# A change to a kernel

A Trainium2 kernel in raw Bass for eight cores. Each change is traced through the code before it is run; then its result is given, and at the end why.

## The inputs

From the reference program:

~~~python
kernel_name = 'mk_seq_postln_d1_jaxref_1024_d3841e'
def setup_inputs(seed: int = 0):
    np.random.seed(seed)
    _w = jnp.asarray
    def _L0_attn_setup():
        import jax, jax.numpy as jnp
        import numpy as np
        import math
        B, T, C = (2, 2048, 1024)
        H = 16
        D = C // H
        def alibi_slopes(n_heads):
            start = 2.0 ** (-2.0 ** (-(math.log2(n_heads) - 3)))
            return jnp.asarray([start * start ** i for i in range(n_heads)], dtype=jnp.float32)
        key = jax.random.key(seed)
        ks = jax.random.split(key, 6)
        x = jax.random.normal(ks[0], (B, T, C), dtype=jnp.float32)
        W_attn = jax.random.normal(ks[1], (C, 3 * C), dtype=jnp.float32) * 0.02
        b_attn = jnp.zeros((3 * C,), dtype=jnp.float32)
        W_proj = jax.random.normal(ks[2], (C, C), dtype=jnp.float32) * 0.02
        b_proj = jnp.zeros((C,), dtype=jnp.float32)
        temperature = jnp.ones((1,), dtype=jnp.float32) * 2.0
        return {'x': x, 'W_attn': W_attn, 'b_attn': b_attn, 'W_proj': W_proj, 'b_proj': b_proj, 'temperature': temperature}
    _L0_attn_in = _L0_attn_setup()
    def _L0_ffn_setup():
        import jax, jax.numpy as jnp
        import numpy as np
        D_IN, D_HID = (1024, 4096)
        def _ternary(key, shape):
            return jax.random.randint(key, shape, -1, 2).astype(jnp.float32)
        def _tlin(x, w, s):
            return jnp.einsum('bsi,oi->bso', x, w) * s
        key = jax.random.key(seed)
        ks = jax.random.split(key, 12)
        inv = lambda fan: 1.0 / np.sqrt(fan).astype(np.float32)
        return {'x': jax.random.normal(ks[0], (4, 2048, D_IN), dtype=jnp.float32), 'w1_w': _ternary(ks[1], (D_HID, D_IN)), 'w1_s': jax.random.uniform(ks[2], (D_HID,), dtype=jnp.float32) * inv(D_IN), 'w2_w': _ternary(ks[3], (D_HID, D_IN)), 'w2_s': jax.random.uniform(ks[4], (D_HID,), dtype=jnp.float32) * inv(D_IN), 'h1_w': _ternary(ks[5], (D_HID, D_HID)), 'h1_s': jax.random.uniform(ks[6], (D_HID,), dtype=jnp.float32) * inv(D_HID), 'h2_w': _ternary(ks[7], (D_HID, D_HID)), 'h2_s': jax.random.uniform(ks[8], (D_HID,), dtype=jnp.float32) * inv(D_HID), 'w3_w': _ternary(ks[9], (D_IN, D_HID)), 'w3_s': jax.random.uniform(ks[10], (D_IN,), dtype=jnp.float32) * inv(D_HID)}
    _L0_ffn_in = _L0_ffn_setup()
    _d = {
        "L0_attn_x": _L0_attn_in["x"],
        "L0_attn_W_attn": _L0_attn_in["W_attn"],
        "L0_attn_b_attn": _L0_attn_in["b_attn"],
        "L0_attn_W_proj": _L0_attn_in["W_proj"],
        "L0_attn_b_proj": _L0_attn_in["b_proj"],
        "L0_attn_temperature": _L0_attn_in["temperature"],
        "L0_ffn_w1_w": _L0_ffn_in["w1_w"],
        "L0_ffn_w1_s": _L0_ffn_in["w1_s"],
        "L0_ffn_w2_w": _L0_ffn_in["w2_w"],
        "L0_ffn_w2_s": _L0_ffn_in["w2_s"],
        "L0_ffn_h1_w": _L0_ffn_in["h1_w"],
        "L0_ffn_h1_s": _L0_ffn_in["h1_s"],
        "L0_ffn_h2_w": _L0_ffn_in["h2_w"],
        "L0_ffn_h2_s": _L0_ffn_in["h2_s"],
        "L0_ffn_w3_w": _L0_ffn_in["w3_w"],
        "L0_ffn_w3_s": _L0_ffn_in["w3_s"],
    }
    _x0 = _d["L0_attn_x"]
    _d["L0_attn_x"] = jax.random.normal(jax.random.fold_in(jax.random.key(seed), 1), (4, 4096, 1024), dtype=_x0.dtype)
    del _x0
    return _d
~~~

## The kernel

This version passes the check below. Parts that the changes do not touch are left out, as marked.

~~~python
import math
import contextlib
import numpy as np
import ml_dtypes
import concourse.bass as bass
import concourse.mybir as mybir
from concourse.bass_utils import run_bass_kernel_spmd
F32 = mybir.dt.float32
BF16 = mybir.dt.bfloat16
AX = mybir.AxisListType
ALU = mybir.AluOpType
ACT = mybir.ActivationFunctionType
bf16 = ml_dtypes.bfloat16
B, T, C, H, D, HID = 4, 4096, 1024, 16, 64, 4096
NT = 2048
SUBS = ([0, 3, 4, 7, 8, 11, 12, 15], [1, 2, 5, 6, 9, 10, 13, 14])
NEG = -1.0e20
NSLOT = 4
NPT = 3
NST = 8
# ... lines 21 to 23 left out
P2 = []
for _J in range(4):
    P2 += [(_J, kt, 2, 0, 512) for kt in range(0, 8 * _J + 4, 2)]
    P2 += [(_J, 8 * _J + 4, 4, 256, 256)]
NR = len(P2)
assert len(P1) == 2 * NR
P2_END = [sum(p[0] <= J for p in P2) for J in range(4)]
# ... lines 31 to 36 stand in the diff
    WSLOTS += [("h", _p, k) for k in range(128)]
    WSLOTS += [("w3", _p, k) for k in range(16)]
WIDX = {w: n for n, w in enumerate(WSLOTS)}
WVAL, _tot = [], [0] * NW
for _n, _w in enumerate(WSLOTS):
    _tot[_n % NW] += 32 if _w[0] == "w12" else 16
    WVAL.append(_tot[_n % NW])
class Local:
    def __init__(self, sem):
        self.sem, self.n = sem, 0
    def inc(self, ins):
        self.n += 1
        ins.then_inc(self.sem, 1)
        return self.n
def _build():
    nc = bass.Bass("TRN2", target_bir_lowering=False)
    def inp(name, shape, dtype=F32):
        return nc.dram_tensor(name, list(shape), dtype, kind="ExternalInput")
    def scratch(name, shape, dtype):
        return nc.dram_tensor(name, list(shape), dtype, kind="Internal")
    xT_p = inp("xT_p", [C, T])
    x_own = inp("x_own", [NT, C])
    W_attn = inp("W_attn", [C, 3 * C])
# ... lines 60 to 66 left out
    h2T = inp("h2T", [HID, HID])
    w3T = inp("w3T", [HID, C])
    w3s = inp("w3s", [C])
    scales_in = inp("scales_in", [128, 4, 32])
    bqk_in = inp("bqk_in", [128, 2, 8])
# ... lines 72 to 79 stand in the diff
    x2_scr = scratch("x2_scr", [NT, C], F32)
    vec_scr = scratch("vec_scr", [17, NT], F32)
    rec_scr = scratch("rec_scr", [16, NT], F32)
    ctx = contextlib.ExitStack()
    stage = contextlib.ExitStack()
    def sbP(name, shape, dtype):
        return ctx.enter_context(nc.sbuf_tensor(name, list(shape), dtype))
    def sb(name, shape, dtype):
        return stage.enter_context(nc.sbuf_tensor(name, list(shape), dtype))
    id_bf = sbP("id_bf", [128, 128], BF16)
    tri1_sb = sbP("tri1_sb", [128, 128], BF16)
    tri2_sb = sbP("tri2_sb", [128, 128], BF16)
# ... lines 92 to 94 left out
    bk_sb = sbP("bk_sb", [128, 8], F32)
# ... lines 96 to 98 left out
    bproj_bc = sbP("bproj_bc", [128, C], F32)
    psum = ctx.enter_context(nc.psum_tensor("ps", [128, 4096], F32))
    psum_bf = psum.bitcast(BF16)
    def bank(i, p0=0, p1=128, off=0, n=512):
        return psum[p0:p1, 512 * i + off:512 * i + off + n]
    low = contextlib.ExitStack()
    x_fm = low.enter_context(nc.sbuf_tensor("x_fm", [128, 8, T], BF16))
    low.close()
    low = contextlib.ExitStack()
    y_all = low.enter_context(nc.sbuf_tensor("y_all", [128, 8, NT], BF16))
    Wp_sb = low.enter_context(nc.sbuf_tensor("Wp_sb", [128, 8, C], BF16))
# ... lines 110 to 112 left out
    x2bf = [low.enter_context(nc.sbuf_tensor(f"x2bf{i}", [128, C], BF16)) for i in range(4)]
# ... lines 114 to 117 left out
    V_all = sb("V_all", [128, 32, H, 65], BF16)
    wqk = contextlib.ExitStack()
    Wk_sb = wqk.enter_context(nc.sbuf_tensor("Wk_sb", [128, 8, C], BF16))
    Wq_sb = wqk.enter_context(nc.sbuf_tensor("Wq_sb", [128, 8, C], BF16))
    Wv_sb = wqk.enter_context(nc.sbuf_tensor("Wv_sb", [128, 8, C], BF16))
    bv_bc = wqk.enter_context(nc.sbuf_tensor("bv_bc", [128, C], F32))
    stag = [wqk.enter_context(nc.sbuf_tensor(f"stag{i}", [128, 512], BF16)) for i in range(NST)]
# ... lines 125 to 132 stand in the diff
    Mpart = sb("Mpart", [128, 2, 16, 8], F32)
    Mcols_bf = sb("Mcols_bf", [128, 16], BF16)
    Mt_sb = sb("Mt_sb", [16, 128], BF16)
    rsum = sb("rsum", [128, 16], F32)
    rrec = sb("rrec", [128, 16], F32)
# ... lines 138 to 141 left out
    a_buf = sb("a_buf", [128, 32, 1024], BF16)
    wring = [sb(f"wring{i}", [128, 2048], BF16) for i in range(NW)]
    w3s_bc = sb("w3s_bc", [128, C], F32)
    silu_t = sb("silu_t", [128, 1024], F32)
    lnst = sb("lnst", [128, 10, 16], F32)
    lnst2 = sb("lnst2", [128, 48], F32)
    outb = [sb(f"outb{i}", [128, C], F32) for i in range(2)]
    stage.close()
    a_f32 = a_buf.bitcast(F32)
# ... lines 151 to 160 stand in the diff
    def resid(q, half=None):
        return b_f32[:, 16 + 2 * q:18 + 2 * q, :] if half is None else b_f32[:, 16 + 2 * q + half, :]
    es = contextlib.ExitStack()
# ... lines 164 to 170 stand in the diff
    s_slot = [sem(f"slot{i}") for i in range(NSLOT)]
    s_p1, s_red, s_mbf, s_mini, s_mdma = sem("p1"), sem("red"), sem("mbf"), sem("mini"), sem("mdma")
# ... lines 173 to 182 stand in the diff
    s_h0, s_h1, s_gelu = sem("h0"), sem("h1"), sem("gelu")
    s_w3m, s_w3q, s_w3e, s_dloc = sem("w3m"), sem("w3q"), sem("w3e"), sem("dloc")
    s_res, s_zadd, s_sq = sem("res"), sem("zadd"), sem("sq")
    s_var2, s_sqrt2, s_fin, s_ob = sem("var2"), sem("sqrt2"), sem("fin"), sem("ob")
    s_out = [sem("out0"), sem("out1")]
# ... lines 188 to 193 left out
    def a_gpsimd(e):
        def x_block(j):
            e.dma_start(out=x_fm[:, :, 512 * j:512 * j + 512],
                        in_=xT_p[:, 512 * j:512 * j + 512].rearrange("(c q) m -> q c m", q=128)).then_inc(s_x[j], 16)
# ... lines 198 to 206 stand in the diff
        for j in range(2, 8):
            x_block(j)
        e.dma_start(out=Wv_sb[:], in_=W_attn[:, 2 * C:3 * C].rearrange("(c q) m -> q c m", q=128)).then_inc(s_wv, 16)
        e.dma_start(out=bproj_bc[:], in_=b_proj[None, :].broadcast_to([128, C])).then_inc(s_bp, 16)
        e.memset(V_all[:, :, :, 64:65], 1.0).then_inc(s_mini, 1)
    def a_sync(e):
# ... lines 213 to 215 left out
        e.dma_start(out=bk_sb[:], in_=bqk_in[:, 1, :]).then_inc(s_small, 16)
        e.dma_start(out=id_bf[:], in_=ident[:]).then_inc(s_small, 16)
        e.dma_start(out=tri1_sb[:], in_=tri1[:]).then_inc(s_small, 16)
        e.dma_start(out=tri2_sb[:], in_=tri2[:]).then_inc(s_small, 16)
# ... lines 220 to 223 left out
        e.dma_start(out=bv_bc[:], in_=b_attn[None, 2 * C:3 * C].broadcast_to([128, C])).then_inc(s_bv, 16)
        for g, (kind, oc, j) in enumerate(GROUPS):
            e.wait_ge(s_aev, g + 1)
            scr, col = (K_scr, 512 * j) if kind == "K" else (Q_scr, 512 * (j // 2))
# ... lines 228 to 248 stand in the diff
        e.wait_ge(s_wv, 16)
        for jt in range(32):
            for nh in range(2):
                n = 2 * jt + nh
                if n >= 4:
                    e.wait_ge(s_vev, n - 3)
                for c in range(8):
                    mm = e.matmul(bank(4 + n % 4), x_fm[:, c, 128 * jt:128 * jt + 128],
                                  Wv_sb[:, c, 512 * nh:512 * nh + 512], start=(c == 0), stop=(c == 7))
                mm.then_inc(s_vmm, 1)
    def a_scalar(e):
        e.wait_ge(s_small, 112)
        for g, (kind, oc, j) in enumerate(GROUPS):
            if g >= NST:
                e.wait_ge(s_st[g % NST], 16 * (g // NST))
            if kind == "Q" and g == 16:
# ... lines 265 to 271 stand in the diff
        e.wait_ge(s_small, 112)
        e.tensor_scalar_mul(tstat[0:1, 1:2], tstat[0:1, 0:1], 8.0).then_inc(s_pro, 1)
        e.wait_ge(s_pro, 1)
        e.reciprocal(tstat[0:1, 2:3], tstat[0:1, 1:2]).then_inc(s_pro, 1)
# ... lines 276 to 283 left out
        for jt in range(32):
            for nh in range(2):
                n = 2 * jt + nh
                e.wait_ge(s_vmm, n + 1)
                e.tensor_tensor(V_all[:, jt, 8 * nh:8 * nh + 8, 0:64], bank(4 + n % 4).rearrange("p (h c) -> p h c", c=64),
                                bv_bc[:, 512 * nh:512 * nh + 512].rearrange("p (h c) -> p h c", c=64), ALU.add).then_inc(s_vev, 1)
# ... lines 290 to 293 left out
    RING = []
    RING_AT = {}
    for _g in range(ROUNDS):
        _h, _r = divmod(_g, NR)
        items = [("max", _h - 1)] if _r == 1 and 1 <= _h <= H else []
        if _h < H:
            items += [("tile", _h, 2 * _r), ("tile", _h, 2 * _r + 1)]
# ... lines 301 to 315 stand in the diff
        load_head(1)
        e.wait_ge(s_vev, 64)
        load_head(2)
        load_head(3)
        for h in range(H):
            e.wait_ge(s_red, RING_NO[("max", h)] + 1)
            e.dma_start(out=Qh[h % NSLOT][64:65, :], in_=Mt_sb[:]).then_inc(s_slot[h % NSLOT], 16)
            if 1 <= h and h + 3 < H:
                load_head(h + 3)
    def b_tensor(e):
        def ring(n):
            what, h = RING[n][0], RING[n][1]
            i = h % NSLOT
            if n >= 2:
                e.wait_ge(s_red, n - 1)
            if what == "max":
                e.wait_ge(s_mbf, h + 1)
                mm = e.transpose(psum_bf[0:16, 1024 * (n % 2):1024 * (n % 2) + 128], Mcols_bf[:], id_bf[:])
            else:
                j, kt = P1[RING[n][2]]
# ... lines 336 to 345 stand in the diff
            i = h % NSLOT
            J, kt0, nt, q0, nq = P2[n]
            if n == 0:
                e.wait_ge(s_slot[i], slot_ready(h))
            if u >= 2:
                e.wait_ge(s_exp, u - 1)
# ... lines 352 to 363 stand in the diff
            J, kt0, nt, q0, nq = P2[n]
            m = 4 * h + J
            e.wait_ge(s_exp, u + 1)
            if kt0 == 0 and m >= 2:
# ... lines 368 to 375 stand in the diff
        for g in range(ROUNDS):
            u = g - NR - LAG
            its = RING_AT[g]
# ... lines 379 to 388 left out
    def b_vector(e):
        def recip(h):
# ... lines 391 to 394 left out
            e.reciprocal(rrec[:], rsum[:]).then_inc(s_rec, 1)
        e.memset(Mpart[:], 2.0 * NEG).then_inc(s_mini, 1)
        e.wait_ge(s_mini, 2)
        for g in range(ROUNDS):
            for n in RING_AT[g]:
                e.wait_ge(s_p1, n + 1)
                h = RING[n][1]
                if RING[n][0] == "max":
                    if h >= 1:
                        e.wait_ge(s_slot[(h - 1) % NSLOT], slot_ready(h - 1))
# ... lines 405 to 411 stand in the diff
            h, r = divmod(g, NR)
            if r == 12 and 2 <= h <= 16:
                recip(h - 2)
        recip(15)
    def b_scalar(e):
        def y_copy(m):
            h, J = divmod(m, 4)
            e.wait_ge(s_pv, NR * h + P2_END[J])
            if J == 0 and h >= 2:
                e.wait_ge(s_nrm, h - 1)
            e.copy(yst[h % 2][:, 512 * J:512 * J + 512], bank(6 + m % 2, p1=65)).then_inc(s_yev, 1)
        ends = {NR * h + P2_END[J] - 1: 4 * h + J for h in range(H) for J in range(4)}
        for u in range(NU + PVLAG):
            if u < NU:
                e.wait_ge(s_p2, u + 1)
# ... lines 427 to 433 stand in the diff
        e.wait_ge(s_vmm, 64)
        e.dma_start(out=Wp_sb[:], in_=W_proj.rearrange("(c q) m -> q c m", q=128)).then_inc(s_wp, 16)
        for h in range(H):
# ... lines 437 to 443 left out
            if h >= 1:
                e.wait_ge(s_nrm, h)
            e.dma_start(out=R_bc[:], in_=rec_scr[h:h + 1, :].broadcast_to([64, NT])).then_inc(s_rb, 16)
            e.wait_ge(s_rb, 32 * h + 32)
            if h % 2 == 0:
                e.tensor_tensor(y_all[0:64, h // 2, :], yst[h % 2][0:64, :], R_bc[:], ALU.mult).then_inc(s_nrm, 1)
            else:
                if h >= 3:
                    e.wait_ge(s_yodd, 16 * (h // 2))
                e.tensor_tensor(yodd[:], yst[h % 2][0:64, :], R_bc[:], ALU.mult).then_inc(s_nrm, 1)
                e.wait_ge(s_nrm, h + 1)
                e.dma_start(out=y_all[64:128, h // 2, :], in_=yodd[:]).then_inc(s_yodd, 16)
# ... lines 456 to 488 stand in the diff
        if k >= 2:
            e.wait_ge(s_fm, k - 1)
# ... lines 491 to 493 left out
        for c in range(8):
            mm = e.transpose(psum_bf[0:128, 1024 * b + 128 * c:1024 * b + 128 * (c + 1)], x2bf[k % 4][:, 128 * c:128 * c + 128], id_bf[:])
        mm.then_inc(s_tr, 1)
    def c_tensor(e):
        def proj(tt, ocs):
            for nh in range(2):
# ... lines 500 to 502 left out
                for oc in ocs:
                    mm = e.matmul(bank(b), y_all[:, oc, 128 * tt:128 * tt + 128], Wp_sb[:, oc, 512 * nh:512 * nh + 512],
# ... lines 505 to 511 left out
        for tt in range(3):
# ... lines 513 to 515 left out
        for tt in range(3):
            proj(tt, [7])
        for tt in range(3, 16):
# ... lines 519 to 525 left out
    def c_scalar(e):
        def square(tt):
            e.wait_ge(s_z, 2 * tt + 2)
            if tt >= 1:
                e.wait_ge(s_csq, tt)
            e.activation(silu_bf[:, 0:1024].rearrange("p (a b) -> p a b", a=2), z(tt), ACT.Square,
                         accum_out=lnst[:, 2, tt:tt + 1]).then_inc(s_csq, 1)
        def root(b):
            e.wait_ge(s_var, b + 1)
            e.activation(lnst[:, 7, 2 * b:2 * b + 2], lnst[:, 6, 2 * b:2 * b + 2], ACT.Sqrt).then_inc(s_sqrt, 1)
# ... lines 536 to 540 left out
        for tt in range(16):
# ... lines 542 to 553 left out
    def c_vector(e):
        loc = Local(s_cloc)
        L = lnst
        def var(b):
            t = slice(2 * b, 2 * b + 2)
            e.wait_ge(s_csq, 2 * b + 2)
            e.wait_ge(s_z, 4 * b + 4)
            loc.inc(e.tensor_tensor(L[:, 3, t], L[:, 0, t], L[:, 1, t], ALU.add))
            e.wait_ge(loc.sem, loc.n)
            loc.inc(e.tensor_scalar_mul(L[:, 2:4, t], L[:, 2:4, t], 1.0 / C))
            e.wait_ge(loc.sem, loc.n)
            loc.inc(e.tensor_tensor(L[:, 4, t], L[:, 3, t], L[:, 3, t], ALU.mult))
            e.wait_ge(loc.sem, loc.n)
            loc.inc(e.tensor_tensor(L[:, 4, t], L[:, 2, t], L[:, 4, t], ALU.subtract))
            e.wait_ge(loc.sem, loc.n)
            loc.inc(e.tensor_scalar_add(L[:, 5, t], L[:, 4, t], 1e-5))
            e.wait_ge(loc.sem, loc.n)
            e.reciprocal(L[:, 6, t], L[:, 5, t]).then_inc(s_var, 1)
        def rsigma(b):
            t = slice(2 * b, 2 * b + 2)
            e.wait_ge(s_sqrt, b + 1)
            loc.inc(e.tensor_tensor(L[:, 8, t], L[:, 7, t], L[:, 7, t], ALU.mult))
            e.wait_ge(loc.sem, loc.n)
            loc.inc(e.tensor_tensor(L[:, 8, t], L[:, 8, t], L[:, 5, t], ALU.mult))
            e.wait_ge(loc.sem, loc.n)
            loc.inc(e.tensor_scalar(L[:, 8, t], L[:, 8, t], -0.5, 1.5, ALU.mult, ALU.add))
            e.wait_ge(loc.sem, loc.n)
            loc.inc(e.tensor_tensor(L[:, 9, t], L[:, 7, t], L[:, 8, t], ALU.mult))
            e.wait_ge(loc.sem, loc.n)
        def normed(k):
# ... lines 584 to 595 stand in the diff
            if tt % 2 == 1 and tt >= 3:
                rsigma(tt // 2 - 1)
                normed(tt - 3)
                normed(tt - 2)
        var(7)
# ... lines 601 to 612 left out
    def w_load(e, n):
# ... lines 614 to 621 left out
        elif kind == "h":
            hT, o, half = (h1T, h2T)[k // 64], (k % 64) // 2, k % 2
            e.dma_start(out=w.rearrange("q (c m) -> q c m", m=128),
                        in_=hT[2048 * half:2048 * half + 2048, 128 * o:128 * o + 128]
                        .rearrange("(c q) m -> q c m", q=128)).then_inc(s_w[n % NW], 16)
        else:
            nh, c4 = k // 8, k % 8
            e.dma_start(out=w.rearrange("q (c m) -> q c m", m=512),
                        in_=w3T[512 * c4:512 * c4 + 512, 512 * nh:512 * nh + 512]
                        .rearrange("(c q) m -> q c m", q=128)).then_inc(s_w[n % NW], 16)
    def d_gpsimd(e):
        for n in range(NW, len(WSLOTS)):
            w_load(e, n)
    def d_sync(e):
        e.dma_start(out=w3s_bc[:], in_=w3s[None, :].broadcast_to([128, C])).then_inc(s_w3s, 16)
# ... lines 637 to 651 stand in the diff
        for p in range(2):
            e.wait_ge(s_fm, 8 * p + 8)
            for o in range(32):
                sl = WIDX[("w12", p, o)]
                e.wait_ge(s_w[sl % NW], WVAL[sl])
                w = wring[sl % NW]
                for ts in range(2):
# ... lines 659 to 665 left out
                    for c in range(8):
                        mm = e.matmul(bank(ts), w[:, 128 * c:128 * c + 128],
# ... lines 668 to 676 left out
                    for c in range(8):
                        mm = e.matmul(bank(2 + ts), w[:, 1024 + 128 * c:1024 + 128 * c + 128],
# ... lines 679 to 683 left out
            for k in range(128):
                li, o, half = k // 64, (k % 64) // 2, k % 2
                src = (a_buf, b_buf)[li]
                sl = WIDX[("h", p, k)]
                e.wait_ge(s_w[sl % NW], WVAL[sl])
                w = wring[sl % NW]
                for ts in range(2):
# ... lines 691 to 699 left out
                    for c in range(16):
# ... lines 701 to 706 left out
                        mm = e.matmul(bank(bk), w[:, 128 * c:128 * c + 128], src[:, kk, 512 * ts:512 * ts + 512],
                                      start=(kk == 0), stop=(kk == 31))
                    if ts == 1:
# ... lines 710 to 716 stand in the diff
                w = wring[sl % NW]
                for cc in range(4):
                    c = 4 * c4 + cc
                    if nh == 0:
                        e.wait_ge(s_gelu, 128 * p + 64 + 2 * c + 2)
                    for q in range(8):
# ... lines 723 to 731 left out
                        mm = e.matmul(bank(q), a_buf[:, c, 128 * q:128 * q + 128], w[:, 512 * cc:512 * cc + 512],
                                      start=(c == 0), stop=(c == 31))
                        if c == 31:
# ... lines 735 to 740 stand in the diff
            if 8 * p + q >= 1:
                e.wait_ge(s_sq, 8 * p + q)
            e.activation(bproj_bf[:, 0:1024].rearrange("p (a b) -> p a b", a=2), zrow(q), ACT.Square,
                         accum_out=lnst2[:, 8 + q:9 + q]).then_inc(s_sq, 1)
# ... lines 745 to 750 stand in the diff
                    n = 64 * p + 2 * o + ts
                    m = 2 * o + ts
                    e.wait_ge(s_g1, n + 1)
                    if n >= 2:
                        e.wait_ge(s_glu, n - 1)
                    e.activation(silu_t[:, 512 * ts:512 * ts + 512], bank(ts), ACT.Silu, scale=scales[:, 0, o:o + 1]).then_inc(s_silu, 1)
# ... lines 757 to 762 left out
            for li, dst in enumerate((b_buf, a_buf)):
                for o in range(32):
                    for ts in range(2):
                        if ts == 0:
                            e.wait_ge(s_h0, 64 * p + 32 * li + o + 1)
                        else:
                            e.wait_ge(s_h1, 128 * p + 64 * li + 2 * o + 2)
                        if p == 1 and li == 0 and o == 0 and ts == 0:
# ... lines 771 to 779 stand in the diff
            if p == 0 and nh == 0 and q == 0:
                e.wait_ge(s_w3s, 16)
            e.wait_ge(s_w3q, 16 * p + 8 * nh + q + 1)
            e.scalar_tensor_tensor(zrow(q, nh), bank(q), 1.0, w3s_bc[:, 512 * nh:512 * nh + 512],
                                   ALU.mult, ALU.mult).then_inc(s_w3e, 1)
        def add_resid(p, nh, q):
            e.wait_ge(s_w3e, 16 * p + 8 * nh + q + 1)
            e.wait_ge(s_res, 128 * (p + 1))
            e.tensor_tensor_reduce(out=zrow(q, nh), in0=zrow(q, nh), in1=resid(q, nh), scale=1.0, scalar=0.0,
                                   op0=ALU.add, op1=ALU.add,
                                   accum_out=lnst2[:, 32 + 8 * nh + q:33 + 8 * nh + q]).then_inc(s_zadd, 1)
        def var(p):
            L = lnst2
            e.wait_ge(s_zadd, 16 * p + 16)
            e.wait_ge(s_sq, 8 * p + 8)
            loc.inc(e.tensor_tensor(L[:, 0:8], L[:, 32:40], L[:, 40:48], ALU.add))
            e.wait_ge(loc.sem, loc.n)
            loc.inc(e.tensor_scalar_mul(L[:, 0:16], L[:, 0:16], 1.0 / C))
            e.wait_ge(loc.sem, loc.n)
            loc.inc(e.tensor_tensor(L[:, 16:24], L[:, 0:8], L[:, 0:8], ALU.mult))
            e.wait_ge(loc.sem, loc.n)
            loc.inc(e.tensor_tensor(L[:, 8:16], L[:, 8:16], L[:, 16:24], ALU.subtract))
            e.wait_ge(loc.sem, loc.n)
            loc.inc(e.tensor_scalar_add(L[:, 8:16], L[:, 8:16], 1e-5))
            e.wait_ge(loc.sem, loc.n)
            e.reciprocal(L[:, 16:24], L[:, 8:16]).then_inc(s_var2, 1)
        def rsigma(p):
            L = lnst2
            e.wait_ge(s_sqrt2, p + 1)
            loc.inc(e.tensor_tensor(L[:, 32:40], L[:, 24:32], L[:, 24:32], ALU.mult))
            e.wait_ge(loc.sem, loc.n)
            loc.inc(e.tensor_tensor(L[:, 32:40], L[:, 32:40], L[:, 8:16], ALU.mult))
            e.wait_ge(loc.sem, loc.n)
# ... lines 813 to 818 stand in the diff
                e.wait_ge(loc.sem, loc.n)
            if n >= 2:
                e.wait_ge(s_out[q % 2], 16 * (n // 2))
            e.tensor_scalar(outb[q % 2].rearrange("p (a b) -> p a b", a=2), zrow(q), lnst2[:, q:q + 1],
                            lnst2[:, 40 + q:41 + q], ALU.subtract, ALU.mult).then_inc(s_ob, 1)
        for p in range(2):
            for o in range(32):
                for ts in range(2):
                    n = 64 * p + 2 * o + ts
                    m = 2 * o + ts
# ... lines 829 to 836 stand in the diff
                        if m < 8:
                            add_resid(0, 1, m)
                        elif m == 10:
                            var(0)
                        elif m == 12:
                            rsigma(0)
                        elif 14 <= m < 22:
                            normed(0, m - 14)
            for q in range(8):
# ... lines 846 to 859 stand in the diff
            a_tensor(e)
            b_tensor(e)
            c_tensor(e)
# ... lines 863 to 891 left out
_slope0 = 2.0 ** (-2.0 ** (-(math.log2(H) - 3)))
_SLOPES = [_slope0 * _slope0 ** i for i in range(H)]
def _key_pos(half):
    subs = SUBS[half]
# ... lines 896 to 902 stand in the diff
    subs = SUBS[half]
# ... lines 904 to 910 stand in the diff
        r = _SLOPES[h] * k
        for i in range(3):
# ... lines 913 to 926 stand in the diff
           L0_attn_b_proj, L0_attn_temperature, L0_ffn_w1_w, L0_ffn_w1_s,
           L0_ffn_w2_w, L0_ffn_w2_s, L0_ffn_h1_w, L0_ffn_h1_s, L0_ffn_h2_w,
           L0_ffn_h2_s, L0_ffn_w3_w, L0_ffn_w3_s):
    global _NC
    if _NC is None:
# ... lines 932 to 934 left out
    shared = {
# ... lines 936 to 949 left out
        "bqk_in": np.ascontiguousarray(np.stack(
            [np.asarray(L0_attn_b_attn[0:1024], np.float32).reshape(8, 128).T,
             np.asarray(L0_attn_b_attn[1024:2048], np.float32).reshape(8, 128).T],
            axis=1)),
# ... lines 954 to 959 left out
    for c in range(8):
        b, half = c // 2, c % 2
        subs = SUBS[half]
        xo = np.concatenate([x[b, 256 * g:256 * g + 256, :] for g in subs], axis=0)
        ka, qa = consts_h[half]
# ... lines 965 to 979 left out
~~~

## The check

Each version is built for the chip and then run in the instruction-level simulator with its race detector on. The run must end, and the outputs must be finite and agree with the reference within bounds. A version can fail by a data race, a semaphore race, a deadlock, NaN or inf, wrong values, a read of memory that it has not written, or a refusal by the build. The simulator fills memory that was never written with NaN and refuses most reads of bytes that still belong to an earlier tile.

## Change 1, to the kernel above

~~~diff
--- before.py
+++ after.py
@@ -31,6 +31,7 @@
 NU = H * NR
 ROUNDS = NU + NR + LAG + PVLAG
 NW = 6
+LASTW = 4
 WSLOTS = []
 for _p in range(2):
     WSLOTS += [("w12", _p, o) for o in range(32)]
@@ -72,8 +73,8 @@
     ident = inp("ident", [128, 128], BF16)
     tri1 = inp("tri1", [128, 128], BF16)
     tri2 = inp("tri2", [128, 128], BF16)
-    kaug = inp("kaug", [H, 20, T], BF16)
-    qaug = inp("qaug", [20, NT], BF16)
+    kaug = inp("kaug", [H, 12, T], BF16)
+    qaug = inp("qaug", [12, NT], BF16)
     out_h = nc.dram_tensor("out", [NT, C], F32, kind="ExternalOutput")
     K_scr = scratch("K_scr", [H, 64, T], BF16)
     Q_scr = scratch("Q_scr", [H, 64, NT], BF16)
@@ -125,8 +126,8 @@
     wqk.close()
     Kh, Qh = [], []
     for i in range(NSLOT):
-        Kh.append(sb(f"Kh{i}", [84, T], BF16))
-        Qh.append(sb(f"Qh{i}", [84, NT], BF16))
+        Kh.append(sb(f"Kh{i}", [76, T], BF16))
+        Qh.append(sb(f"Qh{i}", [76, NT], BF16))
         if i == 1:
             R_bc = sb("R_bc", [64, NT], F32)
     PT = [sb(f"PT{i}", [128, 1024], BF16) for i in range(NPT)]
@@ -151,10 +152,7 @@
     silu_bf = silu_t.bitcast(BF16)
     bproj_bf = bproj_bc.bitcast(BF16)
     def z(tt):
-        i = 8 + 2 * (tt % 8)
-        return a_f32[:, i:i + 2, :]
-    def xb(tt):
-        i = 24 + 2 * (tt % 2)
+        i = 8 + 2 * ((tt % 12 + 5) % 10) if tt % 12 < 10 else 28 + 2 * (tt % 12 - 10)
         return a_f32[:, i:i + 2, :]
     def zrow(q, half=None):
         return b_f32[:, 2 * q:2 * q + 2, :] if half is None else b_f32[:, 2 * q + half, :]
@@ -164,7 +162,8 @@
     def sem(name):
         return es.enter_context(nc.semaphore(name))
     s_x = [sem(f"xl{j}") for j in range(8)]
-    s_wk, s_wq, s_wv = [sem("wk0"), sem("wk1")], [sem("wq0"), sem("wq1")], sem("wv")
+    s_x0c = [sem(f"x0c{c}") for c in range(8)]
+    s_wq, s_wv = [sem("wq0"), sem("wq1")], sem("wv")
     s_small, s_sbc, s_bv, s_pro = sem("small"), sem("sbcl"), sem("bv"), sem("pro")
     s_amm, s_aev, s_vmm, s_vev = sem("amm"), sem("aev"), sem("vmm"), sem("vev")
     s_st = [sem(f"st{i}") for i in range(NST)]
@@ -173,10 +172,10 @@
     s_p2, s_exp, s_pv, s_yev = sem("p2"), sem("exp"), sem("pv"), sem("yev")
     s_rs, s_rec, s_rw, s_rb, s_nrm, s_yodd = sem("rs"), sem("rec"), sem("rw"), sem("rb"), sem("nrm"), sem("yodd")
     s_wp, s_bp = sem("wp"), sem("bp")
-    s_xo = [sem("xo0"), sem("xo1")]
+    s_xo = [sem(f"xo{i}") for i in range(12)]
     s_xb, s_cmm, s_z, s_csq, s_cloc = sem("xb"), sem("cmm"), sem("z"), sem("csq"), sem("cloc")
     s_var, s_sqrt, s_x2, s_x2b, s_tr, s_fm = sem("var"), sem("sqrt"), sem("x2"), sem("x2b"), sem("tr"), sem("fm")
-    s_x2w = [sem(f"x2w{i}") for i in range(4)]
+    s_x2w = [sem(f"x2w{i}") for i in range(16)]
     s_w3s = sem("w3s")
     s_w = [sem(f"w{i}") for i in range(NW)]
     s_g1, s_g2, s_silu, s_glu = sem("g1"), sem("g2"), sem("silu"), sem("glu")
@@ -198,9 +197,9 @@
         def w_half(dst, off, i, sems):
             e.dma_start(out=dst[:, :, 512 * i:512 * i + 512],
                         in_=W_attn[:, off + 512 * i:off + 512 * i + 512].rearrange("(c q) m -> q c m", q=128)).then_inc(sems[i], 16)
-        x_block(0)
-        w_half(Wk_sb, C, 0, s_wk)
-        w_half(Wk_sb, C, 1, s_wk)
+        for c in range(8):
+            e.dma_start(out=x_fm[:, c, 0:512], in_=xT_p[128 * c:128 * c + 128, 0:512]).then_inc(s_x0c[c], 16)
+            e.dma_start(out=Wk_sb[:, c, :], in_=W_attn[128 * c:128 * c + 128, C:2 * C]).then_inc(s_x0c[c], 16)
         x_block(1)
         w_half(Wq_sb, 0, 0, s_wq)
         w_half(Wq_sb, 0, 1, s_wq)
@@ -228,21 +227,26 @@
             e.dma_start(out=scr[2 * oc:2 * oc + 2, :, col:col + 512].rearrange("h d t -> (h d) t"),
                         in_=stag[g % NST][:]).then_inc(s_st[g % NST], 16)
     def a_tensor(e):
+        for c in range(8):
+            e.wait_ge(s_x0c[c], 32)
+            for oc in range(8):
+                mm = e.matmul(bank(oc), Wk_sb[:, c, 128 * oc:128 * oc + 128], x_fm[:, c, 0:512], start=(c == 0), stop=(c == 7))
+                if c == 7:
+                    mm.then_inc(s_amm, 1)
         for g, (kind, oc, j) in enumerate(GROUPS):
+            if g < 8:
+                continue
             if kind == "K" and oc == 0:
                 e.wait_ge(s_x[j], 16)
-            if j == 0 and oc % 4 == 0:
-                e.wait_ge(s_wk[oc // 4], 16)
             if kind == "Q" and j == 1 and oc % 4 == 0:
                 e.wait_ge(s_wq[oc // 4], 16)
-            if g >= 4:
-                e.wait_ge(s_aev, g - 3)
+            e.wait_ge(s_aev, g - 7 if g < 12 else g - 3)
             for c in range(8):
                 if kind == "K":
                     mm = e.matmul(bank(g % 4), Wk_sb[:, c, 128 * oc:128 * oc + 128], x_fm[:, c, 512 * j:512 * j + 512],
                                   start=(c == 0), stop=(c == 7))
                 else:
-                    own = x_fm[:, c, 512 * (j - 1):512 * (j + 1)].rearrange("p (a b) -> p a b", b=512)[:, :, 0:256]
+                    own = x_fm[:, c, 512 * (j - 1):512 * (j + 1)].rearrange("p (a b) -> p a b", b=512)[:, :, 256:512]
                     mm = e.matmul(bank(g % 4).rearrange("p (a b) -> p a b", b=256), Wq_sb[:, c, 128 * oc:128 * oc + 128], own,
                                   start=(c == 0), stop=(c == 7))
             mm.then_inc(s_amm, 1)
@@ -265,7 +269,7 @@
                 e.wait_ge(s_pro, 5)
             e.wait_ge(s_amm, g + 1)
             if kind == "K":
-                e.activation(stag[g % NST][:], bank(g % 4), ACT.Identity, bias=bk_sb[:, oc:oc + 1], scale=1.0).then_inc(s_aev, 1)
+                e.activation(stag[g % NST][:], bank(g if g < 8 else g % 4), ACT.Identity, bias=bk_sb[:, oc:oc + 1], scale=1.0).then_inc(s_aev, 1)
             else:
                 e.activation(stag[g % NST][:], bank(g % 4), ACT.Identity, bias=bq_s[:, oc:oc + 1], scale=sbc[:, 0:1]).then_inc(s_aev, 1)
     def a_vector(e):
@@ -301,15 +305,20 @@
         RING_AT[_g] = list(range(len(RING), len(RING) + len(items)))
         RING += items
     RING_NO = {it: n for n, it in enumerate(RING)}
+    def p1_width(j, kt):
+        return 384 if kt == j // 2 and j % 2 == 0 else 512
+    def unit_cut(n):
+        J, kt0, nt, q0, nq = P2[n]
+        return 128 if kt0 + nt in (8 * J + 4, 8 * J + 8) else 0
     def b_sync(e):
         def load_head(h):
             i = h % NSLOT
             if h >= NSLOT:
                 e.wait_ge(s_pv, NR * (h - NSLOT + 1))
             e.dma_start(out=Kh[i][0:64, :], in_=K_scr[h]).then_inc(s_slot[i], 16)
-            e.dma_start(out=Kh[i][64:84, :], in_=kaug[h]).then_inc(s_slot[i], 16)
+            e.dma_start(out=Kh[i][64:76, :], in_=kaug[h]).then_inc(s_slot[i], 16)
             e.dma_start(out=Qh[i][0:64, :], in_=Q_scr[h]).then_inc(s_slot[i], 16)
-            e.dma_start(out=Qh[i][64:84, :], in_=qaug[:]).then_inc(s_slot[i], 16)
+            e.dma_start(out=Qh[i][64:76, :], in_=qaug[:]).then_inc(s_slot[i], 16)
         for i in range(NST):
             e.wait_ge(s_st[i], 16 * (NG // NST))
         load_head(0)
@@ -336,10 +345,11 @@
                 if RING[n][2] == 0:
                     e.wait_ge(s_slot[i], slot_loads(h))
                 last = kt == j // 2
-                mm = e.matmul(bank(n % 2), Qh[i][0:84, 128 * j:128 * j + 128], Kh[i][0:84, 512 * kt:512 * kt + 512],
+                w = p1_width(j, kt)
+                mm = e.matmul(bank(n % 2, n=w), Qh[i][0:76, 128 * j:128 * j + 128], Kh[i][0:76, 512 * kt:512 * kt + w],
                               start=True, stop=not last)
                 if last:
-                    mm = e.matmul(bank(n % 2, off=128 * (j % 2), n=128), id_bf[:], tri1_sb[:], start=False, stop=True)
+                    mm = e.matmul(bank(n % 2, off=w - 128, n=128), id_bf[:], tri1_sb[:], start=False, stop=True)
             mm.then_inc(s_p1, 1)
         def scores(u):
             h, n = divmod(u, NR)
@@ -352,12 +362,12 @@
             for t in range(nt):
                 kt = kt0 + t
                 b, off = 2 + 2 * (u % 2) + (t * nq) // 512, (t * nq) % 512
-                tri = kt - 8 * J - (4 if q0 else 0)
-                tri = tri if tri in (0, 1) and kt >= 8 * J and (q0 or kt < 8 * J + 2) else None
-                mm = e.matmul(bank(b, off=off, n=nq), Kh[i][0:84, 128 * kt:128 * kt + 128],
-                              Qh[i][0:84, 512 * J + q0:512 * J + q0 + nq], start=True, stop=tri is None)
-                if tri is not None:
-                    mm = e.matmul(bank(b, off=off + 128 * tri, n=128), id_bf[:], tri2_sb[:], start=False, stop=True)
+                tri = unit_cut(n) and t >= nt - 2
+                c0 = unit_cut(n) if t == nt - 1 else 0
+                mm = e.matmul(bank(b, off=off, n=nq - c0), Kh[i][0:76, 128 * kt:128 * kt + 128],
+                              Qh[i][0:76, 512 * J + q0 + c0:512 * J + q0 + nq], start=True, stop=not tri)
+                if tri:
+                    mm = e.matmul(bank(b, off=off, n=128), id_bf[:], tri2_sb[:], start=False, stop=True)
             mm.then_inc(s_p2, 1)
         def values(u):
             h, n = divmod(u, NR)
@@ -368,8 +378,9 @@
                 e.wait_ge(s_yev, m - 1)
             for t in range(nt):
                 kt = kt0 + t
-                mm = e.matmul(bank(6 + m % 2, p1=65, off=q0, n=nq), V_all[:, kt, h, :], PT[u % NPT][:, nq * t:nq * t + nq],
-                              start=(kt == 0), stop=(kt == 8 * J + 7))
+                c0 = unit_cut(n) if t == nt - 1 else 0
+                mm = e.matmul(bank(6 + m % 2, p1=65, off=q0 + c0, n=nq - c0), V_all[:, kt, h, :],
+                              PT[u % NPT][:, nq * t:nq * t + nq - c0], start=(kt == 0), stop=(kt == 8 * J + 7))
             mm.then_inc(s_pv, 1)
         e.wait_ge(s_aev, NG)
         e.wait_ge(s_small, 112)
@@ -405,7 +416,7 @@
                     e.tensor_copy(Mt_sb[:], psum_bf[0:16, 1024 * (n % 2):1024 * (n % 2) + 128]).then_inc(s_red, 1)
                 else:
                     j, kt = P1[RING[n][2]]
-                    e.reduce_max(Mpart[:, h % 2, j, kt:kt + 1], bank(n % 2), axis=AX.X).then_inc(s_red, 1)
+                    e.reduce_max(Mpart[:, h % 2, j, kt:kt + 1], bank(n % 2, n=p1_width(j, kt)), axis=AX.X).then_inc(s_red, 1)
                     if RING[n][2] == 2 * NR - 1:
                         e.wait_ge(s_red, n + 1)
                         e.reduce_max(Mcols_bf[:], Mpart[:, h % 2], axis=AX.X).then_inc(s_mbf, 1)
@@ -427,7 +438,8 @@
                 if u >= NPT:
                     e.wait_ge(s_pv, u - NPT + 1)
                 b0 = 2 + 2 * (u % 2)
-                e.activation(PT[u % NPT][:], psum[:, 512 * b0:512 * b0 + 1024], ACT.Exp).then_inc(s_exp, 1)
+                w = 1024 - unit_cut(u % NR)
+                e.activation(PT[u % NPT][:, 0:w], psum[:, 512 * b0:512 * b0 + w], ACT.Exp).then_inc(s_exp, 1)
             if u - PVLAG in ends:
                 y_copy(ends[u - PVLAG])
     def b_gpsimd(e):
@@ -456,33 +468,41 @@
     TLAG = 5
     def c_gpsimd(e):
         def add_bias(tt):
-            e.wait_ge(s_xo[tt % 2], 16 * (tt // 2 + 1))
-            e.tensor_tensor(xb(tt), xb(tt), bproj_bc[:].rearrange("p (a b) -> p a b", a=2), ALU.add).then_inc(s_xb, 1)
+            e.wait_ge(s_xo[tt % 12], 16 * (tt // 12 + 1))
+            e.tensor_tensor(z(tt), z(tt), bproj_bc[:].rearrange("p (a b) -> p a b", a=2), ALU.add).then_inc(s_xb, 1)
         e.wait_ge(s_bp, 16)
-        add_bias(0)
-        add_bias(1)
+        for tt in range(5):
+            add_bias(tt)
         e.wait_ge(s_pv, NU)
         e.wait_ge(s_nrm, H)
         for n in range(NW):
             w_load(e, n)
-        for tt in range(2, 16):
+        for tt in range(5, 16):
             add_bias(tt)
     def c_sync(e):
         def load_x(tt):
-            if tt >= 2:
-                e.wait_ge(s_z, 2 * (tt - 1))
-            e.dma_start(out=xb(tt), in_=x_own[128 * tt:128 * tt + 128, :].rearrange("p (a b) -> p a b", a=2)).then_inc(s_xo[tt % 2], 16)
+            if tt >= 12:
+                e.wait_ge(s_x2w[tt - 12], 16)
+                e.wait_ge(s_x2b, tt - 11)
+            e.dma_start(out=z(tt), in_=x_own[128 * tt:128 * tt + 128, :].rearrange("p (a b) -> p a b", a=2)).then_inc(s_xo[tt % 12], 16)
         def store(tt):
             e.wait_ge(s_x2, tt + 1)
-            e.dma_start(out=x2_scr[128 * tt:128 * tt + 128, :].rearrange("p (a b) -> p a b", a=2), in_=z(tt)).then_inc(s_x2w[tt % 4], 16)
+            e.dma_start(out=x2_scr[128 * tt:128 * tt + 128, :].rearrange("p (a b) -> p a b", a=2), in_=z(tt)).then_inc(s_x2w[tt], 16)
         e.wait_ge(s_pv, 14 * NR)
-        load_x(0)
-        load_x(1)
-        for tt in range(2, 16):
+        for tt in range(5):
             load_x(tt)
-            if tt >= 4:
-                store(tt - 4)
+        e.wait_ge(s_pv, NU)
+        for tt in range(5, 10):
+            load_x(tt)
+        e.wait_ge(s_nrm, H)
+        load_x(10)
+        load_x(11)
+        for tt in range(5):
+            store(tt)
         for tt in range(12, 16):
+            load_x(tt)
+            store(tt - 7)
+        for tt in range(9, 16):
             store(tt)
     def c_transpose(e, k):
         e.wait_ge(s_x2b, k + 1)
@@ -584,12 +604,9 @@
             e.tensor_scalar(z(k), z(k), L[:, 3, k:k + 1], L[:, 9, k:k + 1], ALU.subtract, ALU.mult).then_inc(s_x2, 1)
         for tt in range(16):
             e.wait_ge(s_xb, tt + 1)
-            if tt >= 8:
-                e.wait_ge(s_x2w[tt % 4], 16 * ((tt - 8) // 4 + 1))
-                e.wait_ge(s_x2b, tt - 7)
             for nh in range(2):
                 e.wait_ge(s_cmm, 2 * tt + nh + 1)
-                e.tensor_tensor_reduce(out=z(tt)[:, nh, :], in0=bank(2 * (tt % 3) + nh), in1=xb(tt)[:, nh, :], scale=1.0,
+                e.tensor_tensor_reduce(out=z(tt)[:, nh, :], in0=bank(2 * (tt % 3) + nh), in1=z(tt)[:, nh, :], scale=1.0,
                                        scalar=0.0, op0=ALU.add, op1=ALU.add, accum_out=L[:, nh, tt:tt + 1]).then_inc(s_z, 1)
             if tt % 2 == 0 and tt >= 2:
                 var(tt // 2 - 1)
@@ -637,15 +654,18 @@
         for p in range(2):
             e.wait_ge(s_h1, 128 * p + 128)
             if p == 0:
-                for i in range(4):
-                    e.wait_ge(s_x2w[i], 64)
+                for i in range(16):
+                    e.wait_ge(s_x2w[i], 16)
             for q in range(8):
                 n = 8 * p + q
                 e.dma_start(out=resid(q), in_=x2_scr[128 * n:128 * n + 128, :].rearrange("p (a b) -> p a b", a=2)).then_inc(s_res, 16)
             for q in range(8):
                 n = 8 * p + q
                 e.wait_ge(s_ob, n + 1)
-                e.dma_start(out=out_h[128 * n:128 * n + 128, :], in_=outb[q % 2][:]).then_inc(s_out[q % 2], 16)
+                if p == 0:
+                    e.dma_start(out=out_h[128 * n:128 * n + 128, :], in_=outb[q % 2][:]).then_inc(s_out[q % 2], 16)
+                else:
+                    e.dma_start(out=out_h[128 * n:128 * n + 128, :].rearrange("p (a b) -> p a b", a=2), in_=zrow(q)).then_inc(s_out[q % 2], 16)
         for i in range(2):
             e.wait_ge(s_out[i], 128)
     def d_tensor(e):
@@ -710,7 +730,7 @@
                         mm.then_inc(s_h1, 1)
                     elif half == 1:
                         mm.then_inc(s_h0, 1)
-            for k in range(16):
+            for k in range(16 - LASTW * p):
                 nh, c4 = k // 8, k % 8
                 sl = WIDX[("w3", p, k)]
                 e.wait_ge(s_w[sl % NW], WVAL[sl])
@@ -735,6 +755,18 @@
                             mm.then_inc(s_w3q, 1)
                 if c4 < 7:
                     mm.then_inc(s_w3m, 1)
+            if p == 1:
+                for k in range(16 - LASTW, 16):
+                    sl = WIDX[("w3", p, k)]
+                    e.wait_ge(s_w[sl % NW], WVAL[sl])
+                for q in range(8):
+                    for k in range(16 - LASTW, 16):
+                        w = wring[WIDX[("w3", p, k)] % NW]
+                        for cc in range(4):
+                            c = 4 * (k % 8) + cc
+                            mm = e.matmul(bank(q), a_buf[:, c, 128 * q:128 * q + 128], w[:, 512 * cc:512 * cc + 512],
+                                          start=False, stop=(c == 31))
+                    mm.then_inc(s_w3q, 1)
     def d_scalar(e):
         def square(p, q):
             e.wait_ge(s_zadd, 16 * p + 8 + q + 1)
@@ -745,6 +777,9 @@
         def root(p):
             e.wait_ge(s_var2, p + 1)
             e.activation(lnst2[:, 24:32], lnst2[:, 16:24], ACT.Sqrt).then_inc(s_sqrt2, 1)
+        def root_pair(b):
+            e.wait_ge(s_var2, b + 2)
+            e.activation(lnst2[:, 24 + 2 * b:26 + 2 * b], lnst2[:, 16 + 2 * b:18 + 2 * b], ACT.Sqrt).then_inc(s_sqrt2, 1)
         for p in range(2):
             for o in range(32):
                 for ts in range(2):
@@ -771,9 +806,10 @@
                             e.wait_ge(s_ob, 8)
                         e.activation(dst[:, o, 512 * ts:512 * ts + 512], bank(4 + 2 * (o % 2) + ts), ACT.Gelu,
                                      scale=scales[:, 2 + li, o:o + 1]).then_inc(s_gelu, 1)
-        for q in range(8):
-            square(1, q)
-        root(1)
+        for b in range(4):
+            square(1, 2 * b)
+            square(1, 2 * b + 1)
+            root_pair(b)
     def d_vector(e):
         loc = Local(s_dloc)
         def scale_out(p, nh, q):
@@ -813,6 +849,38 @@
             loc.inc(e.tensor_scalar(L[:, 32:40], L[:, 32:40], -0.5, 1.5, ALU.mult, ALU.add))
             e.wait_ge(loc.sem, loc.n)
             loc.inc(e.tensor_tensor(L[:, 40:48], L[:, 24:32], L[:, 32:40], ALU.mult))
+        def var_pair(b):
+            L = lnst2
+            t, sq, ve, rt, s0, s1 = [slice(o + 2 * b, o + 2 * b + 2) for o in (0, 8, 16, 24, 32, 40)]
+            e.wait_ge(s_zadd, 24 + 2 * b + 2)
+            e.wait_ge(s_sq, 8 + 2 * b + 2)
+            loc.inc(e.tensor_tensor(L[:, t], L[:, s0], L[:, s1], ALU.add))
+            e.wait_ge(loc.sem, loc.n)
+            loc.inc(e.tensor_scalar_mul(L[:, t], L[:, t], 1.0 / C))
+            loc.inc(e.tensor_scalar_mul(L[:, sq], L[:, sq], 1.0 / C))
+            e.wait_ge(loc.sem, loc.n)
+            loc.inc(e.tensor_tensor(L[:, ve], L[:, t], L[:, t], ALU.mult))
+            e.wait_ge(loc.sem, loc.n)
+            loc.inc(e.tensor_tensor(L[:, sq], L[:, sq], L[:, ve], ALU.subtract))
+            e.wait_ge(loc.sem, loc.n)
+            loc.inc(e.tensor_scalar_add(L[:, sq], L[:, sq], 1e-5))
+            e.wait_ge(loc.sem, loc.n)
+            e.reciprocal(L[:, ve], L[:, sq]).then_inc(s_var2, 1)
+        def rsigma_pair(b):
+            L = lnst2
+            t, sq, ve, rt, s0, s1 = [slice(o + 2 * b, o + 2 * b + 2) for o in (0, 8, 16, 24, 32, 40)]
+            e.wait_ge(s_sqrt2, b + 2)
+            loc.inc(e.tensor_tensor(L[:, s0], L[:, rt], L[:, rt], ALU.mult))
+            e.wait_ge(loc.sem, loc.n)
+            loc.inc(e.tensor_tensor(L[:, s0], L[:, s0], L[:, sq], ALU.mult))
+            e.wait_ge(loc.sem, loc.n)
+            loc.inc(e.tensor_scalar(L[:, s0], L[:, s0], -0.5, 1.5, ALU.mult, ALU.add))
+            e.wait_ge(loc.sem, loc.n)
+            loc.inc(e.tensor_tensor(L[:, s1], L[:, rt], L[:, s0], ALU.mult))
+            e.wait_ge(loc.sem, loc.n)
+            for q in (2 * b, 2 * b + 1):
+                e.tensor_scalar(zrow(q), zrow(q), lnst2[:, q:q + 1], lnst2[:, 40 + q:41 + q],
+                                ALU.subtract, ALU.mult).then_inc(s_ob, 1)
         def normed(p, q):
             n = 8 * p + q
             if q == 0:
@@ -829,8 +897,8 @@
                     e.wait_ge(s_g2, n + 1)
                     e.wait_ge(s_silu, n + 1)
                     if n == 16:
-                        for i in range(4):
-                            e.wait_ge(s_x2w[i], 64)
+                        for i in range(16):
+                            e.wait_ge(s_x2w[i], 16)
                     e.scalar_tensor_tensor(a_buf[:, o, 512 * ts:512 * ts + 512], bank(2 + ts), scales[:, 1, o:o + 1],
                                            silu_t[:, 512 * ts:512 * ts + 512], ALU.mult, ALU.mult).then_inc(s_glu, 1)
                     if p == 1:
@@ -846,14 +914,17 @@
                 scale_out(p, 0, q)
             for q in range(8):
                 add_resid(p, 0, q)
-            for q in range(8):
-                scale_out(p, 1, q)
-        for q in range(8):
-            add_resid(1, 1, q)
-        var(1)
-        rsigma(1)
-        for q in range(8):
-            normed(1, q)
+            if p == 0:
+                for q in range(8):
+                    scale_out(p, 1, q)
+        for b in range(4):
+            for q in (2 * b, 2 * b + 1):
+                scale_out(1, 1, q)
+                add_resid(1, 1, q)
+            if b >= 1:
+                rsigma_pair(b - 1)
+            var_pair(b)
+        rsigma_pair(3)
     with nc.Block() as block:
         @block.tensor
         def _(e):
@@ -896,7 +967,7 @@
     out = []
     for p in range(8):
         own = subs[p]
-        for g in (own, 4 * p + 1 - own):
+        for g in (4 * p + 1 - own, own):
             out.append(256 * g + np.arange(256))
     return np.concatenate(out)
 def _host_consts(half):
@@ -904,7 +975,7 @@
     pos = _key_pos(half)
     idx = np.arange(T)
     pair, part = idx // 512, (idx % 512) // 128
-    ka = np.zeros((H, 20, T), dtype=bf16)
+    ka = np.zeros((H, 12, T), dtype=bf16)
     ka[:, 0, :] = bf16(-1.0)
     k = pos.astype(np.float64)
     for h in range(H):
@@ -913,14 +984,12 @@
             ka[h, 1 + i] = r.astype(np.float32).astype(bf16)
             r = r - ka[h, 1 + i].astype(np.float64)
     q = np.arange(NT)
-    qa = np.zeros((20, NT), dtype=np.float32)
+    qa = np.zeros((12, NT), dtype=np.float32)
     qa[1:4] = 1.0
     for p in range(8):
-        ka[:, 4 + p, :] = ((pair == p) & (part >= 2)).astype(np.float32)
-        ka[:, 12 + p, :] = ((pair == p) & (part == 1)).astype(np.float32)
+        ka[:, 4 + p, :] = ((pair == p) & (part < 2)).astype(np.float32)
         if subs[p] % 2 == 0:
             qa[4 + p, 256 * p:256 * p + 256] = NEG
-        qa[12 + p, 256 * p:256 * p + 128] = NEG
     return ka, qa.astype(bf16)
 _NC = None
 def kernel(L0_attn_x, L0_attn_W_attn, L0_attn_b_attn, L0_attn_W_proj,
~~~

### Trace

1. The hunks in order.
- `LASTW = 4`: a constant for the last w3 weights.
- `kaug`/`qaug` and `Kh`/`Qh`: 20 to 12 rows, 84 to 76 partitions.
- `z(tt)`: 12 places in `a_f32`; `xb` goes away.
- Semaphores: `s_x0c` (8) replaces `s_wk`; `s_xo` grows to 12, `s_x2w` to 16.
- Phase A: chunked loads of x block 0 and Wk; eight K groups open in banks 0 to 7; Q reads columns 256:512.
- Phase B: `p1_width`, `unit_cut`, narrower matmuls, maxima, exps and values.
- Phase C: bias add and z in place; new loads and stores.
- Phase D: last four w3 weights run q-outermost in p=1; LayerNorm by pairs; output straight from `zrow`.
- Host: key order (other, own), masks for `part < 2`.

2. Phase A loads. For each c two DMAs add 16 to `s_x0c[c]`, and `e.wait_ge(s_x0c[c], 32)` needs both in full. They cover all of Wk and x columns 0:512. Printed uses of `s_x[j]` in `a_tensor` begin at g=8 (j=1), so the missing `x_block(0)` starves no printed wait. Later V and Q matmuls read block 0 behind these waits on the same queue.

3. Phase A banks. Do eight open groups disturb each other? Each has its own bank, and by the Trainium skill a `first_mm` matmul clears only the written bits of its own 2 KiB bank. At c=7 `s_amm` rises in order oc=0..7, so `s_amm >= g+1` means group g is done, and the scalar reads `bank(g if g < 8 else g % 4)`. Reuse: g=8 waits `s_aev` 1 (bank 0 of g=0), g=11 waits 4, g=12 waits 9 (bank 0 of g=8). V's banks 4 to 7 come after later groups waited for much higher `s_aev`. Sound.

4. Key order. The host gives each 512-key pair as other 256, own 256. Q takes `[:, :, 256:512]`, the own part. With an even own block the other lies later, and `qa[4 + p]` = NEG against `part < 2` masks it; with an odd own block the other is earlier and visible. Rows: 1 + 3 + 8 = 12, and 64 + 12 = 76. This agrees everywhere.

5. First pass scores. j=0: kt=0 is last, w=384 (other 256, own first 128), triangle at 256, the diagonal. j=1: w=512, triangle at 384, diagonal of the second own half; the first own half is rightly visible. j=15, kt=7: 512 likewise. `reduce_max` reads exactly `n=p1_width(j, kt)`, so no unwritten column is read.

6. Second pass. J=0, unit (0,2,2,0,512): kt0+nt=4, cut 128. t=0, key tile 2: 512 queries, triangle at columns 0:128. t=1, tile 3: queries 128..511 in columns 0:384 of the second bank, triangle at its start. Exp reads 512+384=896 columns, all written. Unit (0,4,4,256,256): tiles 4, 5, 6 full, tile 7 from query 384, at bank offset 256, width 128; total 512+256+128=896. For J=3 the ends are 28 and 32, the same pattern. Unit (0,0,2) is not cut.

7. Does a later `start=True` in the same bank spoil an earlier piece? t=2 completes its triangle add before t=3 starts; the clear drops bits, not data, and nothing more is added to t=2's columns. Values: t=1 sends `PT[:, 512:896]` to offset 128, width 384; t=3 sends `PT[:, 768:896]` to offset 384. The kt=0 matmul is 512 wide, so all columns are set first. This holds.

8. Places of z. tt=0..4 use rows 18..27, tt=5..9 rows 8..17, tt=10, 11 rows 28..31, and tt=12..15 repeat rows 18..25. Early loads at `14 * NR` must hit only memory of finished heads. The lines fixing the base of `a_buf` are left out. The printed sizes fit a base 32768 bytes after V_all's start: V_all then ends at offset 33792, Kh0..Qh1 fill 33792..58368 and R_bc follows. Rows 18..27 are bytes 36864..57344, inside the head 12 and 13 slots; rows 8..17 wait `s_pv, NU`; rows 28..31 wait `s_nrm, H`. The three gates match that layout, though the base itself is unseen.

9. Reuse of z. `load_x(12)` waits `s_x2w[0]` 16 (store landed) and `s_x2b` 1; load 15 waits `s_x2w[3]` and `s_x2b` 4. Square precedes normalisation through `s_csq`, so all readers of the place are covered. `s_xo[0]` wants 16 then 32, with one DMA in flight at a time. Bias then tensor_tensor_reduce follow through `s_xb`; input and output have identical addresses.

10. Can the sync queue block the vector for ever? Load 12 stands behind stores 0..4 (x2 count 5), load 15 behind store 7 (count 8). After tt=11 `normed(8)` and `normed(9)` have run, count 10. The old waits at tt=15 asked for `s_x2b` 8; now 4. The scalar's copy lines are left out, but the demand is weaker. No cycle appears.

11. Removed waits in the vector loop: `s_x2w[tt % 4]` and `s_x2b`, both moved into `load_x`. FFN writes of `a_buf` row 8 (n=16) wait all 16 `s_x2w`; rows 0..7 hold no z. `c_tensor` precedes FFN matmuls on its queue.

12. w3 tail. p=1: k=0..11 in the first loop, then 12..15, four of six ring slots. Their loads replace k=6..9, whose signals (`s_w3m`, and `s_w3q` for k=7) come in the first loop. Nothing loads after k=15, so the dropped `s_w3m` increments have no ring successor. Per q one `s_w3q` gives 24+q+1, as `scale_out(1,1,q)` wants.

13. Pairs. `s_zadd` stands at 24 before them; `var_pair(b)` waits 26+2b and `s_sq` 10+2b. `root_pair(b)` waits `s_var2` b+2, and `rsigma_pair(b)` waits `s_sqrt2` b+2; var(0) and root(0) supply the first. Could pair b+1's square write what `var_pair(b)` uses? Columns 8+2b+2 against 8+2b: disjoint. s0/s1 of later pairs stay untouched by `rsigma_pair(b-1)`. Scalar does squares, then root b; vector adds pair b+1 before rsigma b: no loop.

14. Output. `zrow(q)` is rewritten after its square through `s_sq`, the DMA waits `s_ob` 8+q+1, and `s_out` totals 4*16 + 4*16 = 128 each. No intermediate p=1 wait remains on it. All stores see `s_x2w` complete before `x2_scr` is read.

15. Forecast. No fault was followed to a failure. The riskiest new access is the early load of five x tiles over attention memory, closed by `e.wait_ge(s_pv, 14 * NR)` as far as the printed sizes tell; the unseen base of `a_buf` is the remaining doubt, which would show as a data race. The version is expected to pass.

Verdict before the run: it passes the check (chance of passing: 84 in 100).

### Result

The version passed the check.

## Why change 1 passed

A near version failed with a semaphore race:

~~~text
SemaphoreRace: SP (I-29125) waits for semaphore $179 x2w0 >= 16, which can be met by SP (I-29116) (incremented it to 16) and also by SP (I-29124) (incremented it to 32): on hardware the wait may pass after either.
~~~

From that version to this one:

~~~diff
--- before.py
+++ after.py
@@ -176,5 +176,5 @@
     s_xb, s_cmm, s_z, s_csq, s_cloc = sem("xb"), sem("cmm"), sem("z"), sem("csq"), sem("cloc")
     s_var, s_sqrt, s_x2, s_x2b, s_tr, s_fm = sem("var"), sem("sqrt"), sem("x2"), sem("x2b"), sem("tr"), sem("fm")
-    s_x2w = [sem(f"x2w{i}") for i in range(4)]
+    s_x2w = [sem(f"x2w{i}") for i in range(16)]
     s_w3s = sem("w3s")
     s_w = [sem(f"w{i}") for i in range(NW)]
@@ -483,10 +483,10 @@
         def load_x(tt):
             if tt >= 12:
-                e.wait_ge(s_x2w[tt % 4], 16 * ((tt - 12) // 4 + 1))
+                e.wait_ge(s_x2w[tt - 12], 16)
                 e.wait_ge(s_x2b, tt - 11)
             e.dma_start(out=z(tt), in_=x_own[128 * tt:128 * tt + 128, :].rearrange("p (a b) -> p a b", a=2)).then_inc(s_xo[tt % 12], 16)
         def store(tt):
             e.wait_ge(s_x2, tt + 1)
-            e.dma_start(out=x2_scr[128 * tt:128 * tt + 128, :].rearrange("p (a b) -> p a b", a=2), in_=z(tt)).then_inc(s_x2w[tt % 4], 16)
+            e.dma_start(out=x2_scr[128 * tt:128 * tt + 128, :].rearrange("p (a b) -> p a b", a=2), in_=z(tt)).then_inc(s_x2w[tt], 16)
         e.wait_ge(s_pv, 14 * NR)
         for tt in range(5):
@@ -655,6 +655,6 @@
             e.wait_ge(s_h1, 128 * p + 128)
             if p == 0:
-                for i in range(4):
-                    e.wait_ge(s_x2w[i], 64)
+                for i in range(16):
+                    e.wait_ge(s_x2w[i], 16)
             for q in range(8):
                 n = 8 * p + q
@@ -898,6 +898,6 @@
                     e.wait_ge(s_silu, n + 1)
                     if n == 16:
-                        for i in range(4):
-                            e.wait_ge(s_x2w[i], 64)
+                        for i in range(16):
+                            e.wait_ge(s_x2w[i], 16)
                     e.scalar_tensor_tensor(a_buf[:, o, 512 * ts:512 * ts + 512], bank(2 + ts), scales[:, 1, o:o + 1],
                                            silu_t[:, 512 * ts:512 * ts + 512], ALU.mult, ALU.mult).then_inc(s_glu, 1)
~~~

The place where the change could most easily break is the reuse of z places in `c_sync`. `load_x(12)` overwrites the place of z(0), which `store(0)` reads by DMA, and a wait on a store's semaphore must prove that this store has finished.

SP issues `store(0)` to `store(4)` first, then `load_x(12)`. The near version used four semaphores, `s_x2w[tt % 4]`. There `store(0)` takes x2w0 to 16 and `store(4)` takes it to 32, both issued before the wait for 16. The message names these: I-29116 and I-29124 are the increments, I-29125 the wait. The spacing fits five wait-and-DMA pairs.

In this version `s_x2w[tt]` has sixteen members and one store each, so `e.wait_ge(s_x2w[tt - 12], 16)` can be met by `store(tt - 12)` alone. `e.wait_ge(s_x2b, tt - 11)` covers the other reader.

The rule comes from the message. The Trainium skill's DMA page gives the chip's side: two DMAs in flight on one semaphore can fill a count with early engine completions, so each slot needs its own.

The kernel before the change also shared `s_x2w[tt % 4]`, but waited in `c_vector`. There no SP queue order placed `store(4)` ahead of the wait. The printed lines do not show a full order, so what protected it stays open. The pass proves nothing about the chip.

The trace in hindsight. The forecast was right. Step 9 decided it: it matched `load_x(12)` with `s_x2w[0]` at 16 and `load_x(15)` with `s_x2w[3]`, and recounting agrees. It did not ask which other store could meet that wait. The answer is none, since each of the sixteen semaphores gets a single 16.

Step 8 rested on the left-out base of `a_buf`. Step 10 rested in part on the left-out scalar lines, and step 12 on the left-out `w_load` waits. The pass settles these doubts for the simulator: no race appeared in the early z loads, no deadlock, and no fault in the ring.

To carry over. When a change moves a wait on a shared DMA semaphore behind further DMAs on the issuing queue, list every increment already issued on that semaphore. If a later one can also meet the awaited value and is not ordered after the increments that the wait counts, the wait does not identify its DMA.
